# A change to a kernel

A Trainium2 kernel in raw Bass. Each change is traced through the code before it is run; then its result is given, and at the end why.

## The inputs

From the reference program:

~~~python
kernel_name = 'mk_decoder_postln_d2_seqx_r4_847a3f'
~~~

The reference program's inputs, by name, type and shape:

~~~text
x: float32 [16, 128, 512]
ctx_512: float32 [16, 128, 128]
L0_attn_wq: float32 [512, 512]
L0_attn_bq: float32 [512]
L0_attn_wk: float32 [128, 512]
L0_attn_bk: float32 [128]
L0_attn_wv: float32 [128, 512]
L0_attn_bv: float32 [128]
L0_attn_wo: float32 [512, 512]
L0_attn_bo: float32 [512]
L0_xattn_Wq: float32 [2048, 512]
L0_xattn_w_kc_q: float32 [16, 128, 384]
L0_xattn_w_kc_kv: float32 [16, 128, 128]
L0_xattn_W_qr: float32 [16, 384, 64]
L0_xattn_W_kr: float32 [16, 128, 64]
L0_xattn_Wo: float32 [512, 2048]
L0_ffn_w1: float32 [1408, 512]
L0_ffn_w2: float32 [1408, 512]
L0_ffn_w3: float32 [512, 1408]
L1_attn_Wqkv: float32 [512, 1536]
L1_attn_bqkv: float32 [1536]
L1_attn_Wout: float32 [512, 512]
L1_attn_bout: float32 [512]
L1_attn_slopes: float32 [16]
L1_xattn_Wq: float32 [512, 512]
L1_xattn_Wkv_expand: float32 [1024, 128]
L1_xattn_Wout: float32 [512, 512]
L1_ffn_gate_weight: float32 [8, 512]
L1_ffn_gate_up_weights: float32 [8, 704, 512]
L1_ffn_down_weights: float32 [8, 512, 352]
L1_ffn_shared_gate_up: float32 [1408, 512]
L1_ffn_shared_down: float32 [512, 704]
~~~

## The kernel

This version passes the check below. Parts that the changes do not touch are left out, as marked.

~~~python
import concourse.bass as bass
from concourse import mybir
from contextlib import ExitStack
F32 = mybir.dt.float32
F32R = mybir.dt.float32r
U32 = mybir.dt.uint32
ALU = mybir.AluOpType
ACT = mybir.ActivationFunctionType
AX = mybir.AxisListType.X
P = 128
B = 16
DM = 512
C = DM // P
GT = 4
G = B // GT
N = GT * P
H = 16
D = DM // H
KV = 4
XH = 16
XR = 64
XQ = 384
F0 = 1408
NF0 = F0 // P
E = 8
SN = P
MOST = B * P // SN
TILES = (2 * B * P - E) // SN + E
SLOTS = TILES * SN
F1 = 352
NE = E + 2
FT = [128, 128, 96]
EPS = 1e-5
# ... lines 34 to 36 left out
    def __init__(self, sb, i):
        self.six, self.mv = sb(f"six{i}", [P, 6]), sb(f"mv{i}", [P, 2])
        self.ve, self.rs, self.spare = sb(f"ve{i}", [P, 1]), sb(f"rs{i}", [P, 1]), sb(f"spare{i}", [P, 2])
class Transposer:
    def __init__(self, S, xth, xtl, sem, bank_of):
        self.S, self.xth, self.xtl, self.bank_of = S, xth, xtl, bank_of
        self.full, self.hi, self.lo = sem("xt_full"), sem("xt_hi"), sem("xt_lo")
    def on_pe(self, pe, t):
        S = self.S
        for c in range(C):
            m = pe.transpose(S.bank[self.bank_of(t)][:, c * P:(c + 1) * P], S.X[:, t, c * P:(c + 1) * P], S.ident[:, :])
        m.then_inc(self.full, 1)
    def on_act(self, act, t):
        act.wait_ge(self.full, t + 1)
        act.activation(self.xth[:, :, t * P:(t + 1) * P], four(self.S.bank[self.bank_of(t)]), ACT.Copy).then_inc(self.hi, 1)
    def on_dve(self, dve, t):
        dve.wait_ge(self.hi, t + 1)
        cols = slice(t * P, (t + 1) * P)
        dve.tensor_tensor(self.xtl[:, :, cols], four(self.S.bank[self.bank_of(t)]), f32(self.xth[:, :, cols]),
                          ALU.subtract).then_inc(self.lo, 1)
class Chain:
    def __init__(self, eng, sem):
        self.eng, self.sem, self.base, self.k = eng, sem, 0, 0
    def mark(self, ins):
        ins.then_inc(self.sem, 1)
        self.k += 1
        return self.base + self.k
    def link(self, ins):
        self.eng.wait_ge(self.sem, self.mark(ins))
    def wait(self, value):
        self.eng.wait_ge(self.sem, value)
    def turn(self, start, g, per):
        self.base, self.k = start + g * per, 0
def products(pe, out, wh, wl, xh, xl, first, last, **kw):
    pe.matmul(out, wh, xh, start=first, stop=False, **kw)
    pe.matmul(out, wh, xl, start=False, stop=False, **kw)
    return pe.matmul(out, wl, xh, start=False, stop=last, **kw)
class Ahead:
    def __init__(self, ctx, nc):
        words = DM + 3 * P + 3 * XR + P + DM
        sb = lambda n, shape, dt=F32: ctx.enter_context(nc.sbuf_tensor(f"ahead_{n}", shape, dt))
        self.krh, self.krl = sb("krh", [P, XH * XR], F32R), sb("krl", [P, XH * XR], F32R)
        self.kv = sb("kv", [P, B, P])
        self.folds = ExitStack()
        self.fold = [self.folds.enter_context(nc.sbuf_tensor(f"ahead_fold{i}", [P, words], F32)) for i in range(2)]
        self.kr = self.fold[1][:, 0:XH * XR]
class Late:
    def __init__(self, S, sb, sem, rows):
        self.S, self.rows = S, rows
        self.st = [Stats(sb, f"_late{i}") for i in range(len(rows))]
        self.ve, self.rs, self.chain, self.normed = sem("late_ve"), sem("late_rs"), sem("late_chain"), sem("late_normed")
    def on_dve_stats(self, dve):
        ch = Chain(dve, self.chain)
        for st, row in zip(self.st, self.rows):
            norm_stats(dve, ch, self.S.X[:, row, :], st, self.S).then_inc(self.ve, 1)
    def on_pool(self, pool):
        for k, st in enumerate(self.st):
            pool.wait_ge(self.ve, k + 1)
            pool.tensor_tensor(out=st.rs[:, :], in0=st.ve[:, :], in1=self.S.mhalf[:, :], op=ALU.pow).then_inc(self.rs, 1)
    def on_dve_normalize(self, dve):
        for k, (st, row) in enumerate(zip(self.st, self.rows)):
            dve.wait_ge(self.rs, k + 1)
            x = self.S.X[:, row, :]
            dve.tensor_scalar(x, x, st.mv[:, 0:1], st.rs[:, 0:1], ALU.subtract, ALU.mult).then_inc(self.normed, 1)
    def wait_row(self, eng, row):
        if row in self.rows:
            eng.wait_ge(self.normed, self.rows.index(row) + 1)
class Pair:
    def __init__(self, ctx, nc):
        sb = lambda n, shape, dt=F32: ctx.enter_context(nc.sbuf_tensor(f"pair_{n}", shape, dt))
        self.xgh, self.xgl = sb("xgh", [P, C, N], F32R), sb("xgl", [P, C, N], F32R)
        self.wqh, self.wql = sb("wqh", [P, C, DM], F32R), sb("wql", [P, C, DM], F32R)
        self.decay_kv = [sb(n, [P, C, DM], F32R) for n in ("wkh", "wkl", "wvh", "wvl")]
        first, second, third, fourth = self.decay_kv
        self.causal_kv = [first[:, i:i + 1, :] for i in range(C)]
        self.causal_o = (second, fourth)
        self.cgh, self.cgl = third[:, 0, :], third[:, 1, :]
        self.qt, self.kt = sb("qt", [P, 2, C, N]), sb("kt", [P, 2, C, N])
        self.v = sb("v", [P, 2, GT, H * D])
class Phase:
    def __init__(self, nc, name):
        self.nc, self.name, self.ctx, self.sems = nc, name, ExitStack(), []
    def __enter__(self):
        return self
    def sb(self, name, shape, dt=F32):
        return self.ctx.enter_context(self.nc.sbuf_tensor(f"{self.name}_{name}", shape, dt))
    def sem(self, name):
        self.sems.append(self.ctx.enter_context(self.nc.semaphore(f"{self.name}_{name}")))
        return self.sems[-1]
# ... lines 126 to 129 left out
                def _(sp):
                    for s in self.sems[0::5]:
                        sp.sem_clear(s)
                @block.scalar
                def _(act):
                    for s in self.sems[1::5]:
                        act.sem_clear(s)
                @block.vector
                def _(dve):
                    for s in self.sems[2::5]:
                        dve.sem_clear(s)
                @block.gpsimd
                def _(pool):
                    for s in self.sems[3::5]:
                        pool.sem_clear(s)
                @block.tensor
                def _(pe):
                    for s in self.sems[4::5]:
                        pe.sem_clear(s)
        self.ctx.__exit__(*exc)
def four(bank):
    return bank[:, :].rearrange("p (c n) -> p c n", n=P)
def f32(ap):
    return ap.bitcast(F32)
def norm_stats(dve, ch, row, st, S):
    dve.tensor_copy(st.spare[:, 0:1], S.mhalf[:, :])
    ch.link(dve.bn_stats(out=st.six[:, :], in_=row))
    dve.tensor_copy(st.spare[:, 1:2], S.mhalf[:, :])
    ch.link(dve.bn_aggr(out=st.mv[:, :], in_=st.six[:, :]))
    return dve.tensor_scalar(st.ve[:, :], st.mv[:, 1:2], EPS, None, ALU.add)
def attention_phase(nc, S, kind, w):
# ... lines 161 to 166 left out
    NPP = 2 if soft else 4
# ... lines 168 to 304 left out
        def bank_of(e):
            return S.bank[8 - NPP + place[e] % NPP]
        def wait_freed(eng, e):
            if e in act_frees:
                eng.wait_ge(free_a, act_frees[e])
            else:
                eng.wait_ge(free_d, dve_frees[e])
        def unit_banks(h):
            return S.psum[:, 2 * h:2 * h + 2, :].rearrange("p a (j n) -> p (a j) n", n=P)
        def tokens(b):
            return slice((b % GT) * P, (b % GT + 1) * P)
# ... lines 316 to 379 left out
            def bias_row(b, h):
                pool.wait_ge(pp_full, place[("x", b, h)] + 1)
                row = S.X[:, GT * b + h, :]
                pool.tensor_tensor(out=row, in0=row, in1=bor[:, :], op=ALU.add).then_inc(x_biased, 1)
# ... lines 384 to 409 left out
            def split(p):
                src, hi, lo = pieces[p]
                n = src.shape[1] * src.shape[2]
                if kind == "gqa" and p == 1:
                    act.wait_ge(ws_turned, C + 1)
                    act.activation(flat(hi), S.bank[4], ACT.Copy).then_inc(ws_hi, 1)
                else:
                    act.wait_ge(ws_in[p % 2], 16 * (p // 2 + p % 2))
                    act.activation(flat(hi), ws[p % 2][:, 0:n], ACT.Copy).then_inc(ws_hi, 1)
            def split_q():
                for c in range(C):
                    if kind == "gqa":
                        act.wait_ge(ws_turned, c + 1)
                        act.activation(wqh[:, c, :], S.bank[c], ACT.Copy).then_inc(wq_hi, 1)
                    else:
                        act.wait_ge(wq_in[c], 16)
                        act.activation(wqh[:, c, :], ws[0][:, c * DM:(c + 1) * DM], ACT.Copy).then_inc(wq_hi, 1)
# ... lines 427 to 441 left out
            def ternary_quarter(g):
                act.dma_start(tw[:, :, :, :], S.ternary[:, :, :, g * P:(g + 1) * P]).then_inc(tw_in, 16)
# ... lines 444 to 509 left out
            def split(p):
                src, hi, lo = pieces[p]
                n = src.shape[1] * src.shape[2]
                dve.wait_ge(ws_hi, p)
                if kind == "gqa" and p == 1:
                    whole = S.bank[4]
                else:
                    dve.wait_ge(ws_in[p % 2], 16 * (p // 2 + p % 2))
                    whole = ws[p % 2][:, 0:n]
                dve.tensor_tensor(flat(lo), whole, f32(flat(hi)), ALU.subtract).then_inc(ws_lo, 1)
            def constants():
                if kind == "decay":
                    dve.wait_ge(const_hi, 1)
                    upper16 = S.upper[:, :].unsqueeze(1).broadcast_to((P, H, P))
                    ch.link(dve.tensor_tensor(dec[:, :, :], dec[:, :, :], upper16, ALU.mult))
            def normalize(b):
                s = st[b % 2]
                row = S.X[:, b, :]
                dve.wait_ge(rs_done, b + 1)
                dve.tensor_scalar(row, row, s.mv[:, 0:1], s.rs[:, 0:1], ALU.subtract, ALU.mult).then_inc(x_normed, 1)
            def split_q():
                for c in range(C):
                    dve.wait_ge(wq_hi, c + 1)
                    if kind == "gqa":
                        whole = S.bank[c]
                    else:
                        dve.wait_ge(wq_in[c], 16)
                        whole = ws[0][:, c * DM:(c + 1) * DM]
                    dve.tensor_tensor(wql[:, c, :], whole, f32(wqh[:, c, :]), ALU.subtract).then_inc(wq_lo, 1)
                if n_loads:
                    dve.wait_ge(const_in, 16 * n_loads)
            def biases():
                ch.link(dve.tensor_tensor(bt[:, :], bqk[:, :], brp[:, 0, :], ALU.mult))
                ch.link(dve.tensor_tensor(bsw[:, :], bsw[:, :], brp[:, 1, :], ALU.mult))
                ch.link(dve.tensor_tensor(bqk[:, :], bsw[:, :], bt[:, :], ALU.add))
# ... lines 545 to 805 left out
def latent_phase(nc, S, w):
    T = XH // 2
    GB = 2
    NG = B // GB
    NT = GB * P
    CB = DM + 3 * P + 3 * XR + P + DM
    with Phase(nc, "latent") as phase:
# ... lines 813 to 891 left out
        BANKED = ("x", "c", "q", "k", "fm", "fc", "fv")
# ... lines 893 to 907 left out
        def wait_freed(eng, e):
            if e in act_frees:
                eng.wait_ge(free_a, act_frees[e])
            else:
                eng.wait_ge(free_d, dve_frees[e])
        def pair(i):
            return S.psum[:, 2 * i:2 * i + 2, :].rearrange("p a (j n) -> p (a j) n", n=P)
        def folded(s):
            out, at = [], 0
            for n in (DM, 3 * P, 3 * XR, P, DM):
                out.append(fold[s][:, at:at + n])
                at += n
            return out
        def half_dst(what, b, i):
            if what == "x":
                cols = slice(i * P, (i + 1) * P)
                return xgh[:, :, cols], xgl[:, :, cols]
            if what == "c":
                return kvh[:, :], kvl[:, :]
            if what == "fc":
                cols = slice(b * XR, (b + 1) * XR)
                return ch_[:, :, cols], cl_[:, :, cols]
            return vh[:, b, :], vl[:, XH - 1 - b, :]
        def half_src(what, bank):
            if what == "x":
                return four(bank)
            if what == "c":
                return bank[:, 0:NT]
            if what == "fc":
                return bank[:, 0:C * XR].rearrange("p (c r) -> p c r", r=XR)
            return bank
        def wait_half_free(eng, e):
            what, b, i = e
            if what == "x" and i == 0 and b:
                eng.wait_ge(pp_full, place[("q", b - 1, 3)] + 1)
            if what == "c" and b:
                eng.wait_ge(pp_full, place[("k", b - 1, 3)] + 1)
# ... lines 945 to 947 left out
        def _(sp):
            MID, LATE = DM, DM + 3 * P + 3 * XR
# ... lines 950 to 961 left out
        def _(pool):
            late.on_pool(pool)
            for k in range(B - 1):
                pool.wait_ge(ve_done, k + 1)
                pool.tensor_tensor(out=st[k % 2].rs[:, :], in0=st[k % 2].ve[:, :], in1=S.mhalf[:, :],
                                   op=ALU.pow).then_inc(rs_done, 1)
# ... lines 968 to 1007 left out
            def rotate(lo, hi):
                n = hi - lo
                rows, a1, a2 = kv[:, lo:hi, :], t1[:, 0:n, :], t2[:, 0:n, :]
                for s in range(2):
                    to, fro = (slice(k * (P // 2), (k + 1) * (P // 2)) for k in (s, 1 - s))
                    sn = kvr[:, 1, to].unsqueeze(1).broadcast_to((P, n, P // 2))
                    a = dve.tensor_tensor(a1[:, :, to], rows[:, :, fro], sn, ALU.mult)
                ch.link(a)
                ch.link(dve.tensor_tensor(a2, rows, kvr[:, 0, :].unsqueeze(1).broadcast_to((P, n, P)), ALU.mult))
                dve.tensor_tensor(rows, a1, a2, ALU.add).then_inc(kv_rot, 1)
            def normalize(k, b):
                s = st[k % 2]
                row = S.X[:, b, :]
                dve.wait_ge(rs_done, k + 1)
                dve.tensor_scalar(row, row, s.mv[:, 0:1], s.rs[:, 0:1], ALU.subtract, ALU.mult)
# ... lines 1023 to 1166 left out
def ternary_ffn_phase(nc, S, w):
    J = NF0
    with Phase(nc, "ternary") as phase:
        sb, sem = phase.sb, phase.sem
        xth, xtl = sb("xth", [P, C, B * P], F32R), sb("xtl", [P, C, B * P], F32R)
        RB = 3
# ... lines 1173 to 1192 left out
        def over_tokens(eng, body):
            body(0, True)
            with eng.Fori(1, G) as g:
                body(g, False)
        @block.sync
        def _(sp):
            for j in range(J):
                if j >= RB:
                    sp.wait_ge(quant, 3 * (j - RB + 1))
                sp.dma_start(raw[:, j % RB, :, :], S.ternary[:, j, :, :]).then_inc(raw_in[j % RB], 16)
# ... lines 1203 to 1242 left out
            dve.tensor_reduce(tot[:, :], S.tern_part[:, :].rearrange("p (g m) -> p m g", m=3), AX,
                              ALU.add).then_inc(summed, 1)
            dve.wait_ge(total, 1)
            for m in range(3):
                for s in range(2):
                    sign = 0.5 if s == 0 else -0.5
                    dve.tensor_scalar(thr[:, m, s:s + 1], yb[0][:, m:m + 1], sign / (F0 * DM), sign * 1e-8,
                                      ALU.mult, ALU.add).then_inc(thr_done, 1)
            dve.wait_ge(thr_done, 6)
            def compare(j):
                for m in range(3):
                    dve.wait_ge(below_done, 3 * j + m + 1)
                    dve.scalar_tensor_tensor(out=wq[:, j, m, :], in0=raw[:, j % RB, m, :], scalar=thr[:, m, 0:1],
                                             in1=below[:, m, :], op0=ALU.is_gt, op1=ALU.subtract).then_inc(quant, 1)
            for t in range(GT):
                xt.on_dve(dve, t)
            compare(0)
            def stats(g, i):
                norm_stats(dve, ch, S.X[:, g * GT + i, :], st[i], S).then_inc(ve_done, 1)
            def normalize(g, i):
                row = S.X[:, g * GT + i, :]
                dve.wait_ge(rs_done, g * GT + (i + 1))
                dve.tensor_scalar(row, row, st[i].mv[:, 0:1], st[i].rs[:, 0:1], ALU.subtract, ALU.mult)
            def body(g, first):
                if not first:
                    ch.turn(0, g - 1, 2 * GT)
                for j in range(J + 1):
                    if first and j < J:
                        for t in beside[j]:
                            xt.on_dve(dve, t)
                        if j == 0:
                            compare(1)
                    if j < J:
                        dve.wait_ge(sig_done, g * J + (j + 1))
                        dve.wait_ge(up_full, g * J + (j + 1))
                        if j >= 2:
                            dve.wait_ge(hh_done, g * J + (j - 1))
                        dve.tensor_tensor(hf[:, j % 2, :], sg[:, j % 2, :], up[j % 2][:, :], ALU.mult).then_inc(hf_done, 1)
                    if j >= 1:
                        q = (j - 1) % 2
                        dve.wait_ge(hh_done, g * J + j)
                        dve.tensor_tensor(hl[:, q, :], hf[:, q, :], f32(hh[:, q, :]), ALU.subtract).then_inc(hl_done, 1)
                    if first and j == 1:
                        late.on_dve_stats(dve)
                    if first and j == 3:
                        late.on_dve_normalize(dve)
                    if first and j + 2 < J:
                        compare(j + 2)
                    if not first and 1 <= j <= GT:
                        stats(g - 1, j - 1)
                    if not first and GT < j <= 2 * GT:
                        normalize(g - 1, j - GT - 1)
                for i in range(GT):
                    row = S.X[:, g * GT + i, :]
                    dve.wait_ge(down_done, g * (J * GT) + ((J - 1) * GT + i + 1))
                    dve.tensor_tensor(row, row, yb[i][:, :], ALU.add).then_inc(y_free, 1)
                dve.wait_ge(y_free, g * GT + GT)
            over_tokens(dve, body)
        @block.tensor
        def _(pe):
            pe.wait_ge(summed, 1)
            pe.matmul(yb[0][:, 0:3], S.ones_f[:, :], tot[:, :], start=True, stop=True).then_inc(total, 1)
            for t in range(GT):
                xt.on_pe(pe, t)
            pe.wait_ge(xt.lo, GT)
            pe.wait_ge(thr_done, 6)
            def body(g, first):
                toks = bass.ds(g * N, N)
                def ups(dst, m, j):
                    if first:
                        pe.wait_ge(quant, 3 * j + m + 1)
                    for c in range(C):
                        for n, x in enumerate((xth, xtl)):
                            a = pe.matmul(dst[:, :], wq[:, j, m, c * P:(c + 1) * P], x[:, c, toks],
                                          start=c == 0 and n == 0, stop=c == C - 1 and n == 1)
                    return a
                def down(j):
                    pe.wait_ge(hl_done, g * J + (j + 1))
                    if first:
                        pe.wait_ge(quant, 3 * j + 3)
                    for i in range(GT):
                        for n, h in enumerate((hh, hl)):
                            a = pe.matmul(yb[i][:, :], h[:, j % 2, i * P:(i + 1) * P], wq[:, j, 2, :],
                                          start=j == 0 and n == 0, stop=j == J - 1 and n == 1)
                        a.then_inc(down_done, 1)
                for j in range(J):
                    if j >= 2:
                        pe.wait_ge(sig_done, g * J + (j - 1))
                    ups(gate[j % 2], 0, j).then_inc(gate_full, 1)
                    if j >= 2:
                        pe.wait_ge(hf_done, g * J + (j - 1))
                    if first:
                        for t in beside[j]:
                            late.wait_row(pe, t)
                            xt.on_pe(pe, t)
                        if j == 2:
                            pe.wait_ge(xt.lo, 2 * GT)
                    if j >= 2:
                        down(j - 2)
                    if first and j >= 2 and beside[j]:
                        pe.wait_ge(xt.lo, beside[j][-1] + 1)
                    ups(up[j % 2], 1, j).then_inc(up_full, 1)
                down(J - 2)
                down(J - 1)
                if first:
                    pe.wait_ge(xt.lo, B)
            over_tokens(pe, body)
        blocks.close()
def shared_ffn_phase(nc, S, w):
    WE = 2 * F1 * C + len(FT) * DM
    J = 3
    Q = 2 * J
    EXTRA = DM // 2
    WIDE = [2 * J * P, 2 * (J - 1) * P + P]
    UP_AT, DOWN_AT = [0, EXTRA], [C * WIDE[0], EXTRA + C * WIDE[1]]
    CUT = [c * WIDE[0] for c in range(C + 1)] + [WE]
    CUT1 = [0, EXTRA] + [EXTRA + k * (WE - EXTRA) // 3 for k in range(1, 4)]
    A_DONE, B_DONE = len(CUT) - 1, len(CUT) + len(CUT1) - 2
    with Phase(nc, "shared") as phase:
        sb, sem = phase.sb, phase.sem
        xth = S.ring3[:, 0:C * B * P].rearrange("p (c n) -> p c n", c=C)
        xtl = sb("xtl", [P, C, B * P], F32R)
        raw, weh, wel = S.raw, S.weh, S.wel
        sg, hf = sb("sg", [P, 2, N]), sb("hf", [P, 2, N])
        hh, hl = sb("hh", [P, 2, N], F32R), sb("hl", [P, 2, N], F32R)
        gw = hf[:, 1, 0:C * D].rearrange("p (c e) -> p c e", c=C)
        lg, ex, m8, eq = (S.first_x[:, k * P:(k + 1) * P].rearrange("p (t e) -> p t e", e=E) for k in range(4))
        ix, ixf = sb("ix", [P, B, E], U32), sb("ixf", [P, B, E])
        given_ex = ixf
        low, high = sb("low", [P, B]), sb("high", [P, B])
        mx, rec = sb("mx", [P, B]), sb("rec", [P, B])
        route = sb("route", [P, MOST + E * E + TILES])
        scratch = sb("scratch", [P, 3, P])
        before, past = scratch[:, 0, :], scratch[:, :, :].rearrange("p a n -> p (a n)")[:, 0:TILES * E].rearrange("p (i e) -> p i e", e=E)
        given, slot = (scratch[:, k, :].rearrange("p (t e) -> p t e", e=E) for k in (1, 2))
        count, tiles, start, end = (sb(n, [P, E]) for n in ("count", "tiles", "start", "end"))
        pairs = sb("pairs", [P, E, MOST])
        posf, owner = sb("posf", [P, 2, B]), sb("owner", [P, TILES])
        turns = sb("turns", [P, 2, TILES])
        gate, up, yb = S.bank[0:2], S.bank[2:4], S.bank[4:8]
        raw_in, w_hi, w_lo = sem("raw_in"), sem("w_hi"), sem("w_lo")
        route_in, given_done, ranked = sem("route_in"), sem("given_done"), sem("ranked")
        slots_done, rows_done, scattered, scored = sem("slots_done"), sem("rows_done"), sem("scattered"), sem("scored")
        gw_in, gw_zero, first_x_in = sem("gw_in"), sem("gw_zero"), sem("first_x_in")
        rt_full, rt_copied, lg_full = sem("rt_full"), sem("rt_copied"), sem("lg_full")
        diff_done, ex_done, router_chain = sem("diff_done"), sem("ex_done"), sem("router_chain")
        gate_full, up_full, sig_done = sem("gate_full"), sem("up_full"), sem("sig_done")
        hf_done, hh_done, hl_done = sem("hf_done"), sem("hh_done"), sem("hl_done")
        down_done, y_free = sem("down_done"), sem("y_free")
        blocks = ExitStack()
        block = blocks.enter_context(nc.Block())
        xt = Transposer(S, xth, xtl, sem, lambda t: t % 7)
        def mixed(s, q):
            return s == 1 and q % J == J - 1
        def rows_of(s, q):
            return slice(P // 2, P) if mixed(s, q) else slice(0, P)
        def up_w(t, s, c, col):
            at = UP_AT[s] + c * WIDE[s] + col
            return t[:, s, at:at + P]
        def down_w(t, s, j):
            at = DOWN_AT[s] + j * DM
            if (s, j) == (0, J - 1):
                return [(0, t[:, 0, at:WE]), (EXTRA, t[:, 1, 0:EXTRA])]
            return [(0, t[rows_of(s, j), s, at:at + DM])]
        def ups_done(s, m, q):
            if s == 0:
                return m * Q + q + 1
            return m * 2 * (J - 1) + (2 * Q + (q // J) * (J - 1) + q % J + 1)
        def halves(eng, s):
            if s == 0:
                yield from range(G // 2)
            else:
                with eng.Fori(0, G // 2) as m:
                    yield m
        def over_experts(eng, body):
            for s in range(2):
                body(s, s == 1)
        @block.sync
        def _(sp):
            sp.dma_start(gw[:, :, :], w["router"]).then_inc(gw_in, 16)
            sp.dma_start(route[:, :], w["route"]).then_inc(route_in, 16)
            sp.dma_start(raw[:, :], w["experts"][E * P:(E + 1) * P, :]).then_inc(raw_in, 16)
            sp.wait_ge(w_lo, A_DONE)
            sp.dma_start(raw[:, :], w["experts"][(E + 1) * P:(E + 2) * P, :]).then_inc(raw_in, 16)
            sp.wait_ge(w_lo, B_DONE)
            sp.dma_start(raw[:, :], w["experts"][0:P, :]).then_inc(raw_in, 16)
            sp.wait_ge(scattered, 16 * 2 * B)
            sp.dma_start(S.first_x[:, :], S.x_slots[0:P, :]).then_inc(first_x_in, 16)
            sp.wait_ge(first_x_in, 16)
        @block.gpsimd
        def _(pool):
            pool.wait_ge(slots_done, 1)
            for t in range(B):
                for k in range(2):
                    at = bass.IndirectOffsetOnAxis(ap=S.pos[:, k * B + t:k * B + t + 1], axis=0)
                    pool.indirect_dma_start(S.x_slots, at, S.X[:, t, :], None).then_inc(scattered, 16)
                if t % GT == GT - 1:
                    pool.wait_ge(scattered, 16 * 2 * (t + 1))
            for n in range(2 * B):
                at = bass.IndirectOffsetOnAxis(ap=S.pos[:, n:n + 1], axis=0)
                pool.indirect_dma_start(S.s_slots, at, S.score[:, n:n + 1], None).then_inc(scored, 16)
            pool.wait_ge(scored, 16 * 2 * B)
        @block.scalar
        def _(act):
            for t in range(B):
                xt.on_act(act, t)
            act.wait_ge(raw_in, 16)
            for a, z in zip(CUT, CUT[1:]):
                act.activation(weh[:, 0, a:z], raw[:, a:z], ACT.Copy).then_inc(w_hi, 1)
            act.wait_ge(diff_done, 1)
            act.activation(ex[:, :, :], lg[:, :, :], ACT.Exp).then_inc(ex_done, 1)
            def body(s, last):
                if s == 1:
                    act.wait_ge(raw_in, 48)
                    act.wait_ge(gate_full, 2 * Q + 1)
                    act.activation(weh[:, 0, :], raw[:, :], ACT.Copy).then_inc(w_hi, 1)
                for m in halves(act, s):
                    t = m * Q
                    for q in range(Q + 1):
                        if q >= 1:
                            act.wait_ge(hf_done, t + (2 * Q * s + q))
                            if q >= 3:
                                act.wait_ge(down_done, t * GT + GT * (2 * Q * s + q - 2))
                            b, r = (q - 1) % 2, rows_of(s, q - 1)
                            act.activation(hh[r, b, :], hf[r, b, :], ACT.Copy).then_inc(hh_done, 1)
                        if q < Q:
                            act.wait_ge(gate_full, t + (2 * Q * s + q + 1))
                            if q >= 2:
                                act.wait_ge(hf_done, t + (2 * Q * s + q - 1))
                            n = P // 2 if mixed(s, q) else P
                            act.activation(sg[rows_of(s, q), q % 2, :], gate[q % 2][0:n, :], ACT.Silu).then_inc(sig_done, 1)
                        k = q - 2
                        if s == 0 and m == 0 and 0 <= k < len(CUT1) - 1:
                            act.wait_ge(raw_in, 32)
                            act.activation(weh[:, 1, CUT1[k]:CUT1[k + 1]], raw[:, CUT1[k]:CUT1[k + 1]], ACT.Copy).then_inc(w_hi, 1)
            over_experts(act, body)
        @block.vector
        def _(dve):
            rc = Chain(dve, router_chain)
            dve.memset(scratch[:, 0, :], 0.0).then_inc(gw_zero, 1)
            for t in range(B):
                xt.on_dve(dve, t)
            def low_part(s, cuts, k, done):
                dve.wait_ge(w_hi, done + k + 1)
                a, z = cuts[k], cuts[k + 1]
                dve.tensor_tensor(wel[:, s, a:z], raw[:, a:z], f32(weh[:, s, a:z]), ALU.subtract).then_inc(w_lo, 1)
            for k in range(2):
                low_part(0, CUT, k, 0)
            dve.wait_ge(rt_full, 1)
            dve.tensor_copy(sg[:, 0, :], yb[3]).then_inc(rt_copied, 1)
            for k in range(2, C):
                low_part(0, CUT, k, 0)
            dve.wait_ge(lg_full, 1)
            b8 = lambda t: t.unsqueeze(2).broadcast_to((P, B, E))
            by_tile = yb[2].rearrange("p (i g e) -> p g i e", i=GT, e=D)[:, :, :, 0:E]
            rc.link(dve.tensor_copy(lg[:, :, :].rearrange("p (g i) e -> p g i e", i=GT), by_tile))
            rc.link(dve.tensor_reduce(mx[:, :], lg[:, :, :], AX, ALU.max))
            dve.tensor_tensor(lg[:, :, :], lg[:, :, :], b8(mx[:, :]), ALU.subtract).then_inc(diff_done, 1)
            dve.wait_ge(ex_done, 1)
            rc.link(dve.tensor_reduce(mx[:, :], ex[:, :, :], AX, ALU.add))
            rc.link(dve.reciprocal(rec[:, :], mx[:, :]))
            rc.link(dve.tensor_tensor(ex[:, :, :], ex[:, :, :], b8(rec[:, :]), ALU.mult))
            for t in range(B):
                a = dve.max(out=m8[:, t, :], in_=ex[:, t, :])
            rc.link(a)
            for t in range(B):
                a = dve.max_index(ix[:, t, :], m8[:, t, :], ex[:, t, :])
            rc.link(a)
            rc.link(dve.tensor_copy(ixf[:, :, :], ix[:, :, :]))
            io = S.iota[:, :].unsqueeze(1).broadcast_to((P, B, E))
            for dst, op in ((low, ALU.min), (high, ALU.max)):
                a = dve.tensor_tensor(dst[:, :], ixf[:, :, 0], ixf[:, :, 1], op)
            rc.link(a)
            for dst, first in ((eq, low), (lg, high)):
                a = dve.tensor_tensor(dst[:, :, :], io, b8(first[:, :]), ALU.is_equal)
            rc.link(a)
            dve.tensor_scalar(before[:, :], S.dist[:, :], 0.0, None, ALU.is_gt)
            rc.link(dve.tensor_tensor(given[:, :, :], eq[:, :, :], lg[:, :, :], ALU.add))
            dve.tensor_reduce(count[:, :], given[:, :, :].rearrange("p t e -> p e t"), AX, ALU.add).then_inc(given_done, 1)
            weighed = (m8, given_ex)
            for dst, own in zip(weighed, (eq, lg)):
                a = dve.tensor_tensor(dst[:, :, :], ex[:, :, :], own[:, :, :], ALU.mult)
            rc.link(a)
            for k, dst in enumerate(weighed):
                dve.tensor_reduce(S.score[:, k * B:(k + 1) * B], dst[:, :, :], AX, ALU.add)
            low_part(0, CUT, C, 0)
            def positions():
                dve.wait_ge(route_in, 16)
                steps = route[:, 0:MOST].unsqueeze(1).broadcast_to((P, E, MOST))
                earlier = route[:, MOST:MOST + E * E].rearrange("p (a b) -> p a b", b=E)
                dve.wait_ge(ranked, 1)
                rc.link(dve.tensor_copy(end[:, :], yb[1][:, 0:E]))
                rc.link(dve.tensor_tensor(pairs[:, :, :], end[:, :].unsqueeze(2).broadcast_to((P, E, MOST)), steps, ALU.is_gt))
                rc.link(dve.tensor_reduce(tiles[:, :], pairs[:, :, :], AX, ALU.add))
                rc.link(dve.tensor_tensor(pairs[:, :, 0:E], earlier, tiles[:, :].unsqueeze(1).broadcast_to((P, E, E)), ALU.mult))
                rc.link(dve.tensor_reduce(start[:, :], pairs[:, :, 0:E], AX, ALU.add))
                rc.link(dve.tensor_scalar(start[:, E - 1:E], tiles[:, E - 1:E], -1.0, float(TILES), ALU.mult, ALU.add))
                rc.link(dve.scalar_tensor_tensor(out=slot[:, :, :], in0=start[:, :].unsqueeze(1).broadcast_to((P, B, E)),
                                                 scalar=float(SN), in1=yb[0][:, 0:B * E].rearrange("p (t e) -> p t e", e=E),
                                                 op0=ALU.mult, op1=ALU.add))
                for k, own in ((0, eq), (1, lg)):
                    a = dve.tensor_tensor(own[:, :, :], own[:, :, :], slot[:, :, :], ALU.mult)
                rc.link(a)
                for k, own in ((0, eq), (1, lg)):
                    a = dve.tensor_reduce(posf[:, k, :], own[:, :, :], AX, ALU.add)
                rc.link(a)
                dve.tensor_copy(S.pos[:, :], posf[:, :, :].rearrange("p k t -> p (k t)")).then_inc(slots_done, 1)
            def owners():
                rc.link(dve.tensor_tensor(end[:, :], start[:, :], tiles[:, :], ALU.add))
                tile_ids = route[:, MOST + E * E:MOST + E * E + TILES]
                rc.link(dve.tensor_tensor(past[:, :, :], tile_ids.unsqueeze(2).broadcast_to((P, TILES, E)),
                                          end[:, :].unsqueeze(1).broadcast_to((P, TILES, E)), ALU.is_ge))
                rc.link(dve.tensor_reduce(owner[:, :], past[:, :, :], AX, ALU.add))
                rc.link(dve.tensor_scalar(owner[:, :], owner[:, :], E - 1.0, None, ALU.min))
                for k in range(2):
                    a = dve.tensor_scalar(turns[:, k, :], owner[:, :], 3.0 * k + 3.0, -3.0, ALU.is_ge, ALU.mult)
                rc.link(a)
                rc.link(dve.tensor_tensor(turns[:, 0, :], turns[:, 0, :], turns[:, 1, :], ALU.add))
                dve.tensor_tensor(S.ring[:, :], owner[:, :], turns[:, 0, :], ALU.add).then_inc(rows_done, 1)
                dve.tensor_scalar(S.owner1[:, :], owner[:, :], 1.0, None, ALU.add).then_inc(rows_done, 1)
                dve.tensor_scalar(S.free_at[:, :], end[:, :], 1.0, None, ALU.add).then_inc(rows_done, 1)
                dve.tensor_scalar(S.landed_at[:, :], end[:, :], 1.0, None, ALU.add).then_inc(rows_done, 1)
                dve.wait_ge(rows_done, 4)
            def body(s, last):
                if s == 1:
                    low_part(0, [0, WE], 0, B_DONE)
                for m in halves(dve, s):
                    t = m * Q
                    def sums(gg):
                        if s == 0:
                            dve.wait_ge(scattered, m * (2 * 16 * 2 * GT) + (gg + 1) * 16 * 2 * GT)
                        for i in range(GT):
                            row = S.X[:, bass.ds(m * (2 * GT) + (gg * GT + i), 1), :].rearrange("p a n -> p (a n)")
                            dve.wait_ge(down_done, t * GT + GT * (2 * Q * s) + (gg * J * GT + (J - 1) * GT + i + 1))
                            dve.tensor_tensor(row, row, yb[i][:, :], ALU.add).then_inc(y_free, 1)
                    for q in range(Q + 1):
                        if q >= 1:
                            b, r = (q - 1) % 2, rows_of(s, q - 1)
                            dve.wait_ge(hh_done, t + (2 * Q * s + q))
                            dve.tensor_tensor(hl[r, b, :], hf[r, b, :], f32(hh[r, b, :]), ALU.subtract).then_inc(hl_done, 1)
                        if s == 0 and m == 0 and q == 2:
                            positions()
                        if q == J + 1:
                            sums(0)
                        if q < Q:
                            r = rows_of(s, q)
                            dve.wait_ge(sig_done, t + (2 * Q * s + q + 1))
                            if mixed(s, q):
                                dve.wait_ge(gate_full, t + (2 * Q * s + q + 1))
                            else:
                                dve.wait_ge(up_full, ups_done(s, m, q))
                            if q >= 2:
                                dve.wait_ge(hh_done, t + (2 * Q * s + q - 1))
                            risen = (gate if mixed(s, q) else up)[q % 2]
                            dve.tensor_tensor(hf[r, q % 2, :], sg[r, q % 2, :], risen[r, :], ALU.mult).then_inc(hf_done, 1)
                        if s == 0 and m == 0 and q == 3:
                            owners()
                        if s == 0 and m == 0 and 2 <= q < len(CUT1) + 1:
                            low_part(1, CUT1, q - 2, A_DONE)
                        if q == Q:
                            sums(1)
            over_experts(dve, body)
        @block.tensor
        def _(pe):
            def logits(groups):
                for c in range(C):
                    for k, half in enumerate((xth, xtl)):
                        for g in groups:
                            m = pe.matmul(yb[3][D * g:D * g + D, :], gw[:, c, :], f32(half[:, c, g * N:(g + 1) * N]),
                                          start=False, stop=False)
            def router_rows():
                pe.wait_ge(rt_copied, 1)
                for i in range(GT):
                    m = pe.transpose(yb[2][:, i * P:(i + 1) * P], sg[:, 0, i * P:(i + 1) * P], S.ident[:, :])
                m.then_inc(lg_full, 1)
            for t in range(B):
                if t >= 7:
                    pe.wait_ge(xt.lo, t - 6)
                xt.on_pe(pe, t)
            pe.wait_ge(gw_in, 16)
            pe.wait_ge(gw_zero, 1)
            pe.matmul(yb[3], scratch[:, 0, :], S.ident[:, 0:1].broadcast_to((P, N)), start=True, stop=False)
            pe.wait_ge(xt.lo, B)
            logits(range(G))
            pe.matmul(yb[3][:, 0:1], scratch[:, 0, :], S.ident[:, 0:1], start=False, stop=True).then_inc(rt_full, 1)
            def ranks():
                pe.wait_ge(given_done, 1)
                pe.matmul(yb[0][:, 0:B * E], before[:, :], given[:, :, :].rearrange("p t e -> p (t e)"), start=True, stop=False)
                for t in range(B - 1):
                    n = B - 1 - t
                    pe.matmul(yb[0][:, (t + 1) * E:B * E].rearrange("p (t e) -> p t e", e=E), S.ones_f[:, :],
                              given[:, t:t + 1, :].broadcast_to((P, n, E)), start=False, stop=t == B - 2)
                pe.matmul(yb[1][:, 0:E], S.ones_f[:, :], count[:, :], start=True, stop=True).then_inc(ranked, 1)
            def ups(dst, s, col, toks, first=False):
                for c in range(C):
                    if first:
                        pe.wait_ge(w_lo, c + 1)
                    m = products(pe, dst, up_w(weh, s, c, col), up_w(wel, s, c, col),
                                 xth[:, c, toks], xtl[:, c, toks], c == 0, c == C - 1)
                return m
            def body(s, last):
# ... lines 1644 to 1687 left out
def expert_ffn_phase(nc, S, w):
    WU, WD = 2 * F1 * C, len(FT) * DM
    WE = WU + WD
    J = len(FT)
    HW = J * P
    PIECES = [slice(i * WE // 3, (i + 1) * WE // 3) for i in range(3)]
    NX = 4
# ... lines 1695 to 1725 left out
        def rows(t, i):
            return t[i * P:(i + 1) * P, :]
# ... lines 1728 to 1731 left out
            def load(i):
                sp.dma_start(xin[:, i % NX, :], rows(S.x_slots, i)).then_inc(x_in[i % NX], 16)
            def load_score(i):
                sp.dma_start(sc[:, i % NX:i % NX + 1], rows(S.s_slots, i)).then_inc(s_in[i % NX], 16)
# ... lines 1736 to 1779 left out
            def landed(e):
                at = pool.value_load(S.landed_at[0:1, e:e + 1], min_val=1, max_val=TILES)
                pool.wait_ge(y_copied, at)
                pool.tensor_tensor(out=spare[:, e - E + 6:e - E + 7], in0=spare[:, 0:1], in1=spare[:, 0:1], op=ALU.add)
            def slots(n):
                return bass.IndirectOffsetOnAxis(ap=S.pos[:, n:n + 1], axis=0)
            def norm(k):
                lo, hi = sets[k]
                pool.wait_ge(ve_done, k + 1)
                pool.tensor_tensor(out=rs[:, lo:hi], in0=ve[:, lo:hi], in1=S.mhalf[:, :].broadcast_to((P, hi - lo)),
                                   op=ALU.pow).then_inc(rs_done, 1)
# ... lines 1791 to 1803 left out
            def tokens(i):
                act.wait_ge(tr_full, i + 1)
                if i >= 2:
                    act.wait_ge(up_full, i - 1)
                act.activation(xgh[:, i % 2, :, :], four(tr), ACT.Copy).then_inc(tr_hi, 1)
            def store(i):
                act.wait_ge(tile_done, i + 2)
                if i >= 1:
                    act.wait_ge(y_out[(i - 1) % 2], 16 * ((i - 1) // 2 + 1))
                act.wait_ge(s_in[i % NX], 16 * (i // NX + 1))
                act.activation(ys[:, i % 2, :], yb[i % 2], ACT.Copy, scale=sc[:, i % NX:i % NX + 1]).then_inc(y_copied, 1)
# ... lines 1815 to 1836 left out
            def tokens(i):
                dve.wait_ge(tr_hi, i + 1)
                if i >= 2:
                    dve.wait_ge(up_full, i - 1)
                dve.tensor_tensor(xgl[:, i % 2, :, :], four(tr), f32(xgh[:, i % 2, :, :]), ALU.subtract).then_inc(tr_lo, 1)
# ... lines 1842 to 1854 left out
            def spread(k):
                lo, hi = sets[k]
                dve.wait_ge(mv_done, hi)
                dve.tensor_scalar(ve[:, lo:hi], mv[:, lo:hi, 1], EPS, None, ALU.add).then_inc(ve_done, 1)
            def shifts(k):
                lo, hi = sets[k]
                dve.wait_ge(rs_done, k + 1)
                dve.scalar_tensor_tensor(out=shift[:, lo:hi], in0=mv[:, lo:hi, 0], scalar=-1.0, in1=rs[:, lo:hi],
                                         op0=ALU.mult, op1=ALU.mult).then_inc(shift_done, 1)
# ... lines 1864 to 1884 left out
            def owner(i):
                ring = pe.value_load(S.ring[0:1, i:i + 1], min_val=0, max_val=2)
                order = pe.value_load(S.owner1[0:1, i:i + 1], min_val=1, max_val=E)
                return ring, order
            def transposes(i):
                if i:
                    pe.wait_ge(x_in[i % NX], 16 * (i // NX + (i % NX > 0)))
                    pe.wait_ge(tr_lo, i)
                x = xin[:, i % NX, :] if i else S.first_x
                for c in range(C):
                    m = pe.transpose(tr[:, c * P:(c + 1) * P], x[:, c * P:(c + 1) * P], S.ident[:, :])
                m.then_inc(tr_full, 1)
            def moving(t, ring, lo, n, r=P):
                return t[0:r, bass.ds(ring, 1), lo:lo + n].rearrange("p a n -> p (a n)")
            def ups(dst, i, ring, col):
                for c in range(C):
                    at = c * 2 * F1 + col
                    m = products(pe, dst[:, 0:F1], xgh[:, i % 2, c, :], xgl[:, i % 2, c, :],
                                 moving(weh, ring, at, F1), moving(wel, ring, at, F1), c == 0, c == C - 1)
                return m
            def down(i, ring):
                pe.wait_ge(ht_lo, i + 1)
                if i >= 2:
                    pe.wait_ge(y_copied, i - 1)
                for j in range(J):
                    r, cols = FT[j], slice(j * P, (j + 1) * P)
                    m = products(pe, yb[i % 2], hth[0:r, i % 2, cols], htl[0:r, i % 2, cols],
                                 moving(weh, ring, WU + j * DM, DM, r), moving(wel, ring, WU + j * DM, DM, r),
                                 j == 0, j == J - 1)
                m.then_inc(tile_done, 1)
# ... lines 1915 to 1939 left out
def build(nc, a, out, phases=6):
    with ExitStack() as ctx:
        S = Shared()
        def sb(n, shape, dt=F32):
            return ctx.enter_context(nc.sbuf_tensor(n, shape, dt))
        S.psum = ctx.enter_context(nc.psum_tensor("banks", [P, 8, N], F32))
# ... lines 1946 to 1955 left out
        S.x_slots, S.y_slots = (nc.dram_tensor(n, (SLOTS, DM), F32).ap() for n in ("x_slots", "y_slots"))
        S.pos, S.free_at = sb("pos", [P, 2 * B], U32), sb("free_at", [P, E], U32)
        S.landed_at = sb("landed_at", [P, E], U32)
        S.s_slots = nc.dram_tensor("s_slots", (SLOTS, 1), F32).ap()
# ... lines 1960 to 1965 left out
        S.tril, S.upper, S.causal = (masks.enter_context(nc.sbuf_tensor(n, [P, P], F32)) for n in ("tril", "upper", "causal"))
        loaded, S.ones_set = ctx.enter_context(nc.semaphore("tables_in")), ctx.enter_context(nc.semaphore("ones_set"))
        S.x0_in = [ctx.enter_context(nc.semaphore(f"x0_in{i}")) for i in range(GT)]
        S.fold_in = [ctx.enter_context(nc.semaphore(f"fold_in{i}")) for i in range(2)]
        S.loaded, S.ident_in, S.kv_in = loaded, ctx.enter_context(nc.semaphore("ident_in")), ctx.enter_context(nc.semaphore("kv_in"))
# ... lines 1971 to 1975 left out
            def _(sp):
                for i in range(GT):
                    sp.dma_start(S.X[:, i, :], S.x_dram[:, i, :]).then_inc(S.x0_in[i], 16)
            @block.scalar
            def _(act):
                act.dma_start(S.ident[:, :], a[""]["ident"]).then_inc(S.ident_in, 16)
                act.wait_ge(S.ones_set, 2)
                act.activation(S.warm[:, :], S.mhalf[:, :], ACT.Exp).then_inc(S.ones_set, 1)
            @block.vector
            def _(dve):
                for t, v in ((S.ones_f[:, :], 1.0), (S.mhalf[:, :], -0.5)):
                    dve.memset(t, v).then_inc(S.ones_set, 1)
                dve.wait_ge(S.ones_set, 2)
# ... lines 1989 to 2002 left out
        if phases >= 6:
            pair.close()
            masks.close()
            WE = 2 * F1 * C + len(FT) * DM
# ... lines 2007 to 2013 left out
        else:
            with nc.Block() as block:
                dbg = ctx.enter_context(nc.semaphore("dbg"))
                @block.sync
                def _(sp):
                    sp.dma_start(S.out_dram, S.X[:, :, :]).then_inc(dbg, 16)
                    sp.wait_ge(dbg, 16)
def layouts(i):
    import numpy as np
    def lay(t):
        return np.ascontiguousarray(t.reshape(-1, P, t.shape[1]).transpose(1, 0, 2))
    def rows(t):
        return np.ascontiguousarray(np.broadcast_to(t.reshape(1, -1), (P, t.size)))
    def cols(*ts):
        t = np.concatenate([t.reshape(-1, P) for t in ts]).T
        return np.ascontiguousarray(np.concatenate([t, np.zeros((P, 8 - t.shape[1]), t.dtype)], 1))
# ... lines 2030 to 2070 left out
def tables():
# ... lines 2072 to 2075 left out
    def rope(pos, inv, repeat):
        fr = pos[:, None].astype(f) * inv[None, :]
        e = np.repeat(fr, 2, -1) if repeat else np.concatenate([fr, fr], -1)
        sn = np.sin(e)
        sn[:, :e.shape[1] // 2] *= -1
        return np.stack([np.cos(e), sn])
# ... lines 2082 to 2092 left out
    route = np.tile(np.concatenate([np.arange(MOST) * SN, earlier.reshape(-1), np.arange(TILES)]), (P, 1))
    o = {"expert.route": route, "ident": np.eye(P), "tril": np.where(d >= 0, 1.0, 0.0), "upper": np.where(d <= 0, 1.0, 0.0),
         "causal": np.where(d >= 0, 0.0, -1e38), "dist": np.maximum(-d, 0), "iota": np.tile(np.arange(E), (P, 1)),
# ... lines 2096 to 2098 left out
def kernel(**inputs):
# ... lines 2100 to 2105 left out
    for name, v in arrays.items():
        group, _, key = name.rpartition(".")
        a[group][key] = nc.dram_tensor("in_" + name.replace(".", "_"), v.shape, F32, kind="ExternalInput").ap()
    out = nc.dram_tensor("out", (B, P, DM), F32, kind="ExternalOutput").ap()
# ... lines 2110 to 2113 left out
~~~

## The check

Each version is built for the chip and then run in the instruction-level simulator with its race detector on. The run must end, and the outputs must be finite and agree with the reference within bounds. A version can fail by a data race, a semaphore race, a deadlock, NaN or inf, wrong values, a read of memory that it has not written, or a refusal by the build. The simulator fills memory that was never written with NaN and refuses most reads of bytes that still belong to an earlier tile.

## Change 1, to the kernel above

~~~diff
--- before.py
+++ after.py
@@ -1440,6 +1440,8 @@
                     pool.wait_ge(scattered, 16 * 2 * (t + 1))
             for n in range(2 * B):
                 at = bass.IndirectOffsetOnAxis(ap=S.pos[:, n:n + 1], axis=0)
+                if n >= 2:
+                    pool.wait_ge(scored, 16 * (n - 1))
                 pool.indirect_dma_start(S.s_slots, at, S.score[:, n:n + 1], None).then_inc(scored, 16)
             pool.wait_ge(scored, 16 * 2 * B)
         @block.scalar
~~~

### Trace

1. The diff has one hunk, in the gpsimd block of `shared_ffn_phase`. Before each score scatter with n >= 2 it adds `pool.wait_ge(scored, 16 * (n - 1))`. It touches the semaphore `scored` and the pool queue. No buffer, PSUM bank, shape or index changes. `at` is built before the wait, as a Python object over `S.pos[:, n:n + 1]`.

2. Who increments `scored`? The printed lines have one site: `pool.indirect_dma_start(S.s_slots, at, S.score[:, n:n + 1], None).then_inc(scored, 16)`, issued for n in `range(2 * B)`, which is 32 times with B = 16. The existing wait is `pool.wait_ge(scored, 16 * 2 * B)`, a threshold of 512, equal to 32 increments of 16. That wait asks for everything issued, so exactly one set of completions can meet it.

3. Can the new waits hang? At n = 2, DMAs 0 and 1 have been issued, up to 32 can arrive, and 16 is wanted. At n = 16, 16 DMAs have been issued, up to 256 can arrive, and 240 is wanted. At n = 31, 31 DMAs have been issued, up to 496 can arrive, and 480 is wanted. Each threshold is 16 below what is already on its way, and nothing those DMAs need comes later on the pool queue. No deadlock follows.

4. Which increments meet each threshold? At n = 2, both DMA 0 and DMA 1 are in flight with no wait between them. The value 16 is reached by DMA 0 alone, by DMA 1 alone, or by a mixture of partial increments from both. The question is whether something orders DMA 0's completion before DMA 1's. Both are issued from GpSimd on one queue. The Trainium skill, in "DMA: Bandwidth & Descriptors", says that completion is not ordered by the queue, that the engines finish independently, and that two in-flight DMAs sharing one semaphore can satisfy a count before the earlier one has landed. Nothing orders them, so the wait at n = 2 can be met by different increments.

5. A middle trip, n = 16: the previous wait, at n = 15, wanted 224 with 15 DMAs issued (maximum 240). Then DMA 15 goes out and 240 is wanted out of a possible 256. Any one of the outstanding DMAs may be the incomplete one. The ambiguity persists, because the threshold always trails the issued total by one DMA. At n = 31, 480 is wanted out of a possible 496, which is the same case.

6. How does the surrounding code treat shared DMA semaphores? For `scattered`, the vector engine waits at `(gg + 1) * 16 * 2 * GT`, and pool drains with `pool.wait_ge(scored` having its counterpart `pool.wait_ge(scattered, 16 * 2 * (t + 1))` at t % GT == GT - 1. At t = 3 that is 128, equal to all 8 DMAs issued, before the next is issued. An intermediate threshold is therefore met by one set only. `raw_in` in this phase is also drained between loads, through `w_lo` waits that depend on the earlier load. For `raw_in[j % RB]`, `x_in[i % NX]` and `S.x0_in[i]`, where several loads are in flight, separate semaphores are used. The new wait has neither form.

7. Does the new wait guard data, so that a data race would come first? The score scatters read distinct columns `S.score[:, n:n + 1]` and write rows chosen by `S.pos`. The positions are built to give each token and choice its own slot, as before. No consumer relies on the intermediate counts, and the final wait at 512 still covers the whole transfer. The values stored and the memory ordering are therefore no weaker than before.

8. Neighbours on pool: before the loop stands the drain of `scattered` at t = 15, at 512. After it stands the full `scored` wait. The extra pool delay does not feed back. The vector engine's `sums` waits on `scattered`, which is complete before this loop begins. The semaphore clears sit in `Phase.__exit__`, which is partly left out. The final 512 wait still precedes the end of the block.

9. Weighing: outputs, memory accesses and progress look unaffected. The fault is that `wait_ge(scored, 16)` at n = 2 has two unordered DMAs able to meet it, and it repeats through n = 31. This holds on every schedule, because the second DMA is issued with no wait behind the first. With the race detector on, the forecast is a semaphore race at the first such wait. The remaining doubt is whether the detector objects to a wait that protects no later access.

Verdict before the run: it fails with a semaphore race (chance of passing: 10 in 100).

### Result

The version failed with a semaphore race.

~~~text
SemaphoreRace: Pool (I-14918) waits for semaphore $165 shared_scored >= 16, which can be met by Pool (I-14912) (incremented it to 16) and also by Pool (I-14915) (incremented it to 32): on hardware the wait may pass after either.
~~~

## Trying a fix

Step 4 found it: `shared_scored >= 16` is the wait before score scatter n = 2; I-14912 and I-14915 are likely scatters 0 and 1, both in flight. A repair can give those two separate counts while still letting one scatter stay outstanding.

~~~diff
--- before.py
+++ after.py
@@ -1383,5 +1383,6 @@
         raw_in, w_hi, w_lo = sem("raw_in"), sem("w_hi"), sem("w_lo")
         route_in, given_done, ranked = sem("route_in"), sem("given_done"), sem("ranked")
-        slots_done, rows_done, scattered, scored = sem("slots_done"), sem("rows_done"), sem("scattered"), sem("scored")
+        slots_done, rows_done, scattered = sem("slots_done"), sem("rows_done"), sem("scattered")
+        scored = [sem(f"scored{i}") for i in range(2)]
         gw_in, gw_zero, first_x_in = sem("gw_in"), sem("gw_zero"), sem("first_x_in")
         rt_full, rt_copied, lg_full = sem("rt_full"), sem("rt_copied"), sem("lg_full")
@@ -1442,7 +1443,8 @@
                 at = bass.IndirectOffsetOnAxis(ap=S.pos[:, n:n + 1], axis=0)
                 if n >= 2:
-                    pool.wait_ge(scored, 16 * (n - 1))
-                pool.indirect_dma_start(S.s_slots, at, S.score[:, n:n + 1], None).then_inc(scored, 16)
-            pool.wait_ge(scored, 16 * 2 * B)
+                    pool.wait_ge(scored[n % 2], 16 * (n // 2))
+                pool.indirect_dma_start(S.s_slots, at, S.score[:, n:n + 1], None).then_inc(scored[n % 2], 16)
+            for s in scored:
+                pool.wait_ge(s, 16 * B)
         @block.scalar
         def _(act):
~~~

Before scatter n, `scored[n % 2]` has received exactly n // 2 scatters, so 16 * (n // 2) needs all of them, and scatter n - 1 counts elsewhere. Each semaphore ends at 16 * B = 256, and both are drained. The patch takes one more semaphore, which probably fits. A use of `scored` in left-out lines would break, but none is likely. A pass is expected. Chance of passing: 93 in 100.

The patched version passed the check.

The pass bears out the cause and the patch together; the patched version was not run on a chip. It cures the fault: each wait needs every scatter so far on its own semaphore. Scatter n - 1 may still be outstanding, so the change's limit and its overlap are kept. The price is one semaphore. The forecast's doubt about uses of `scored` in left-out lines, a guess, did not come true.

## Why change 1 failed

Where DMAs add equal amounts to one semaphore, as here, an increment that a wait does not count must be ordered after the wait or after the increments that it counts. The message shows two increments that can each meet the wait, and step 4 gives the ground in the Trainium skill. Before the change, the one wait on `scored` was the drain at 512, which needs all 32 scatters.

On a chip the early pass looks harmless (not run): the scatters read distinct `S.score` columns, nothing consumes the intermediate count, and the final drain still covers all 32.

The trace in hindsight. Step 4 decided it, and the recounted figures of steps 3, 5 and 6 hold. The result settles step 9's doubt: the checker objects even though the wait protects no later access. Step 8 touched the partly left-out `__exit__`, but nothing rested on it. Step 3's finding of no deadlock was not tested by the failing run. The patched version completes although each of its waits needs every scatter issued so far on its semaphore, such as 240 from fifteen scatters at n = 31. No second fault was named.

To carry over. When a throttling wait is added to a stream of DMAs that share one semaphore, compare its threshold with the total issued by then: a threshold below that total, and above what an earlier wait has already drained, can be met by different completions, even if no data depends on the wait, unless the completions that it does not count are ordered after those that it counts.
